# Latent-key cross-attention with layer norms, gating and a feed-forward row mixer

A Trainium2 kernel in raw Bass, and a series of changes to it. Each change is traced through the code, then its result is given.

The kernel runs 8 batches, each as 8 head pairs of 13 key-tile steps, with every engine's queue written out and ordered by counting semaphores. In each step the tensor engine writes transposed scores into one of two banks of ps_s, the scalar engine takes their exponential, and the tensor engine later multiplies high and low parts of the probabilities by the keys in k3 into ps_o. Meanwhile neighbouring pairs and batches are served: maxima go through ps_m to the vector engine, and queries, the row of negated maxima, turned contexts, turned keys and projections share the single bank ps_x. On the tensor engine, take_x guards ps_x by awaiting the count stored in free, which shows that the previous occupant has been read. The gpsimd engine builds the rotated keys of the next batch in k3 under the semaphore prep, and the sync queue moves the queries and loads.

## The inputs

The reference program's inputs, by name, type and shape:

~~~text
x: float32 [8, 256, 256]
ctx_512: float32 [8, 1601, 64]
L0_xattn_Wq: float32 [2048, 256]
L0_xattn_w_kc_q: float32 [16, 128, 192]
L0_xattn_w_kc_kv: float32 [16, 128, 64]
L0_xattn_W_qr: float32 [16, 192, 64]
L0_xattn_W_kr: float32 [16, 64, 64]
L0_xattn_Wo: float32 [256, 2048]
L0_ffn_in_gamma: float32 [256]
L0_ffn_in_beta: float32 [256]
L0_ffn_agg_w: float32 [256, 256]
L0_ffn_agg_b: float32 [256]
L0_ffn_pn_gamma: float32 [256]
L0_ffn_pn_beta: float32 [256]
L0_ffn_d1_w: float32 [256, 1024]
L0_ffn_d1_b: float32 [1024]
L0_ffn_d2_w: float32 [1024, 256]
L0_ffn_d2_b: float32 [256]
L0_ffn_bc_w: float32 [256, 256]
L0_ffn_bc_b: float32 [256]
L0_ffn_gate_w: float32 [256, 256]
L0_ffn_gate_b: float32 [256]
L0_ffn_out_gamma: float32 [256]
L0_ffn_out_beta: float32 [256]
~~~

## The kernel

This version passes the check below. Parts that the changes do not touch are left out, as marked.

~~~python
from contextlib import ExitStack
import numpy as np
import concourse.bass as bass
from concourse import mybir
F32 = mybir.dt.float32
F16 = mybir.dt.float16
BF16 = mybir.dt.bfloat16
ALU = mybir.AluOpType
ACT = mybir.ActivationFunctionType
AX = mybir.AxisListType
B, S, DM = 8, 256, 256
L, DC = 1601, 64
H, DK, DCQ, DR = 16, 128, 192, 64
HID = 1024
HB = HID // 128
K_STEPS = 4
NP = H // 2
QW = 2 * S
KT = 13
TB = NP * KT
LAST = L - 128 * (KT - 1)
LP = 128 * KT
ST = S // 128
XB = ST * DM
SC = 16.0
LAG = 6
MX_OPS = 9
LO_D = (2, 5, 8, 10, 12)
LO_P = tuple(t for t in range(KT) if t not in LO_D)
PV_STEPS = {t: (t - LAG,) for t in range(LAG + 2, KT)}
PV_STEPS[LAG + 1] = (0, 1)
KC = 162
ONE, LOW, FACTOR = DC, DC + 1, 2 * DC + 1
OW = 2 * DC + 1
PREP_OPS = 6
RAW_DMAS = 2
QQ_DMAS = 16 * 6
POST_OPS = 13
FFN_DMAS = 15
def build_xattn_ffn(nc, x, kv, cos_n, sin_n, ident_in, sel_in, wq, wkcq_t, wkckv, wqr, wkr_t, wo_t,
                    in_gamma, in_beta, agg_w, agg_b, pn_gamma, pn_beta, d1_w, d1_b, d2_w, d2_b,
                    bc_w, bc_b, gate_w, gate_b, out_gamma, out_beta, out):
    with ExitStack() as ctx:
        def sb(name, shape, dt=F32):
            return ctx.enter_context(nc.sbuf_tensor(name, shape, dt))
        def sem(name):
            return ctx.enter_context(nc.semaphore(name))
        xs = sb("xs", [128, B * XB])
# ... lines 49 to 80 left out
        z = sb("z", [128, ST, DM])
        gw = sb("gw", [128, 2, DM])
        gb = sb("gb", [128, DM])
        stats = sb("stats", [128, ST, 6])
        mv = sb("mv", [128, ST, 2])
# ... lines 86 to 102 left out
        d2s = xnt[:, 2 * HID:4 * HID].rearrange("p (t m) -> p t m", t=HB)
        aggs, bcs = sb("aggs", [128, 2, DM]), sb("bcs", [128, 2, DM])
        ogs, obs = sb("ogs", [128, DM]), sb("obs", [128, DM])
        ig8, ib8, pg8, pb8, ab8, db8, bb8 = (sb(k, [B, DM]) for k in ("ig8", "ib8", "pg8", "pb8", "ab8", "db8", "bb8"))
        d1bs = sb("d1bs", [128, HB])
        sels = sb("sels", [B, B, 128])
        u_all = big[:, 0:B * XB]
        th, v8, w8 = (sb(k, [B, DM]) for k in ("th", "v8", "w8"))
# ... lines 111 to 114 left out
        ps_m = ctx.enter_context(nc.psum_tensor("ps_m", [128, 3, 512], F32))
        ps_s = ctx.enter_context(nc.psum_tensor("ps_s", [128, 2, 512], F32))
        ps_o = ctx.enter_context(nc.psum_tensor("ps_o", [128, 2, 512], F32))
        ps_x = ctx.enter_context(nc.psum_tensor("ps_x", [128, 512], F32))
        ps_oh = ps_o[:, :, 0:ST * OW].rearrange("p h (s c) -> p h s c", s=ST)
        ps_xh = ps_x[:, :].bitcast(F16)
        in_x = [sem(f"in_x{i}") for i in range(B // 2)]
        in_small, in_wa, in_wb, in_wc, in_tab, in_raw, in_gate, in_ffn, in_row = (
            sem(s) for s in ("in_small", "in_wa", "in_wb", "in_wc", "in_tab", "in_raw", "in_gate", "in_ffn", "in_row"))
        pads, dve_const = sem("pads"), sem("dve_const")
        fold, fold_copied = sem("fold"), sem("fold_copied")
        ln, ln_dev, xn_done, xt_done, xt_copied = (sem(s) for s in ("ln", "ln_dev", "xn_done", "xt_done", "xt_copied"))
        prep, kt_done, kt_copied = sem("prep"), sem("kt_done"), sem("kt_copied")
        q_done, qh_done, ql_done = sem("q_done"), sem("qh_done"), sem("ql_done")
        in_qq = [sem("in_qq0"), sem("in_qq1")]
        mx_done, mx_read, negm_done = sem("mx_done"), sem("mx_read"), sem("negm_done")
# ... lines 131 to 143 left out
        def key_cols(t):
            return slice(128 * t, 128 * t + (128 if t < KT - 1 else LAST))
        def probs(t):
            return pr[:, t, :] if t < KT - 1 else pr_last[:, :]
        def probs_hi(t):
            return probs(t).bitcast(BF16)[:, 1::2]
        def probs_lo(t):
            return plo_all[:, t * QW:(t + 1) * QW] if t < KT - 1 else plo_last[:, :]
        def make_low(eng, t, done):
            r = 128 if t < KT - 1 else LAST
            eng.tensor_tensor(probs_lo(t)[0:r, :], probs(t)[0:r, :], probs_hi(t)[0:r, :], ALU.subtract).then_inc(done, 1)
        def batches(eng, batch):
            batch(0, 0)
            with eng.Fori(0, (B - 2) // 2) as i:
                batch(i * 2 + 1, 1)
                batch(i * 2 + 2, 0)
            batch(B - 1, 1)
        def first(n):
            return isinstance(n, int) and n == 0
        def last(n):
            return isinstance(n, int) and n == B - 1
        @block.sync
        def _(sp):
            sp.dma_start(ident[:, :], ident_in).then_inc(in_small, 16)
            xv = xs[:, :].rearrange("p (b s m) -> p b s m", b=B, s=ST)
            for b in range(0, B, 2):
                sp.dma_start(xv[:, b:b + 2], x[b:b + 2].rearrange("b (s p) m -> p b s m", p=128)).then_inc(in_x[b // 2], 16)
            def load_keys(n):
                sp.dma_start(raw[:, 0:KT - 1, :], kv[n, 0:128 * (KT - 1), :].rearrange("(t p) d -> p t d", p=128)).then_inc(in_raw, 16)
                sp.dma_start(raw[0:LAST, KT - 1, :], kv[n, 128 * (KT - 1):L, :]).then_inc(in_raw, 16)
            sp.dma_start(sinn[:, :, :].rearrange("p t d -> p (t d)"), sin_n).then_inc(in_tab, 16)
            sp.dma_start(cosn[:, :, :].rearrange("p t d -> p (t d)"), cos_n).then_inc(in_tab, 16)
            sp.wait_ge(pads, 1)
            load_keys(0)
            sp.dma_start(wos, wo_t.rearrange("(h k) m -> k h m", k=DK)).then_inc(in_wc, 16)
            sp.dma_start(wkckvs, wkckv.rearrange("h k d -> k h d")).then_inc(in_wc, 16)
            def move_queries(p, g):
                sp.wait_ge(qh_done, g + 1)
                sp.wait_ge(ql_done, g + 1)
                if not (isinstance(g, int) and g < 4):
                    sp.wait_ge(st_done, g * KT - 3 * KT)
                d, r = qq[p % 4], p % 2
                for h in range(2):
                    for j in range(2):
                        sp.dma_start(d[0:64, j, h * S:(h + 1) * S], q_hi[r][64 * h:64 * h + 64, :]).then_inc(in_qq[r], 16)
                    sp.dma_start(d[64:128, 0, h * S:(h + 1) * S], q_lo[r][64 * h:64 * h + 64, :]).then_inc(in_qq[r], 16)
            move_queries(0, 0)
            move_queries(1, 1)
            sp.dma_start(gw[:, :, :], gate_w.rearrange("(t p) m -> p t m", p=128)).then_inc(in_gate, 16)
            sp.dma_start(gb[:, :], gate_b.partition_broadcast(128)).then_inc(in_gate, 16)
            for dst, src in ((aggs, agg_w), (bcs, bc_w)):
                sp.dma_start(dst[:, :, :], src.rearrange("(t p) m -> p t m", p=128)).then_inc(in_ffn, 16)
            for dst, src in ((ogs, out_gamma), (obs, out_beta)):
                sp.dma_start(dst[:, :], src.partition_broadcast(128)).then_inc(in_ffn, 16)
            for dst, src in ((ig8, in_gamma), (ib8, in_beta), (pg8, pn_gamma), (pb8, pn_beta), (ab8, agg_b), (db8, d2_b), (bb8, bc_b)):
                sp.dma_start(dst[:, :], src.partition_broadcast(B)).then_inc(in_ffn, 16)
            sp.dma_start(d1bs[:, :], d1_b).then_inc(in_ffn, 16)
            sp.dma_start(sels[:, :, :], sel_in).then_inc(in_ffn, 16)
            def batch(n, par):
                if not last(n):
                    sp.wait_ge(prep, (n + 1) * PREP_OPS)
                    load_keys(n + 1)
                for p in range(NP - 2 if last(n) else NP):
                    move_queries((p + 2) % NP, n * NP + p + 2)
            batches(sp, batch)
            sp.wait_ge(q_done, B * NP)
            for dst, src in ((d1s, d1_w), (d2s, d2_w)):
                sp.dma_start(dst, src.rearrange("(t p) m -> p t m", p=128)).then_inc(in_ffn, 16)
            sp.wait_ge(post, (B - 1) * POST_OPS + 4)
            sp.dma_start(th[:, :], xs[127:128, :].rearrange("p (b s m) -> p b s m", b=B, s=ST)[:, :, ST - 1, :]).then_inc(in_row, 16)
            for b in range(B):
                sp.wait_ge(final, b + 1)
                sp.dma_start(out[b].rearrange("(s p) m -> p s m", p=128),
                             gates[:, b * XB:(b + 1) * XB].rearrange("p (s m) -> p s m", s=ST)).then_inc(stored, 16)
            sp.wait_ge(stored, 16 * B)
        @block.gpsimd
        def _(pool):
            def keys(n, par, k):
                if k == 0:
                    pool.wait_ge(in_raw, n * (16 * RAW_DMAS) + 16 * RAW_DMAS)
                    if first(n):
                        pool.wait_ge(in_tab, 32)
                        pool.wait_ge(pads, 13)
                else:
                    pool.wait_ge(prep, n * PREP_OPS + k)
                ops = (
                    (rot[:, :, 0:32], raw[:, :, 32:64], sinn[:, :, 0:32], ALU.mult),
                    (rot[:, :, 32:64], raw[:, :, 0:32], sinn[:, :, 32:64], ALU.mult),
                    (raw[:, :, :], raw[:, :, :], cosn[:, :, :], ALU.mult),
                    (k3[par][:, :, 0:DC], raw[:, :, :], rot[:, :, :], ALU.add),
                    (raw[:, :, :], raw[:, :, :], rot[:, :, :], ALU.add),
                    (k3[par][:, :, LOW:LOW + DC], raw[:, :, :], k3[par][:, :, 0:DC], ALU.subtract),
                )
                pool.tensor_tensor(*ops[k]).then_inc(prep, 1)
            for k in range(PREP_OPS):
                keys(0, 0, k)
            when = {1: (0, 1), 2: (2, 3), 3: (4, 5)}
            def batch(n, par):
                for p in range(NP):
                    for t in LO_P:
                        pool.wait_ge(p_done, n * TB + (p * KT + t + 1))
                        make_low(pool, t, lo_p)
                    if not last(n):
                        for k in when.get(p, ()):
                            keys(n + 1, 1 - par, k)
            batches(pool, batch)
            pool.wait_ge(pv_done, B * TB)
            pool.wait_ge(post, B * POST_OPS)
            for i in range(B * ST):
                pool.tensor_scalar(u_all[:, i * DM:(i + 1) * DM], xs[:, i * DM:(i + 1) * DM], mean_all[:, i:i + 1],
                                   rs_all[:, i:i + 1], ALU.subtract, ALU.mult).then_inc(u_ready, 1)
            pool.wait_ge(u_ready, B * ST)
            pool.wait_ge(in_ffn, 16 * FFN_DMAS)
            pool.wait_ge(in_row, 16)
            for i in range(B * ST):
                c = slice(i * DM, (i + 1) * DM)
                pool.tensor_tensor(xs[:, c], xs[:, c], obs[:, :], ALU.add).then_inc(xb_ready, 1)
            for b in range(B):
                c = slice(b * XB, (b + 1) * XB)
                pool.wait_ge(mixed, b + 1)
                pool.tensor_tensor(gates[:, c], gates[:, c], u_all[:, c], ALU.add).then_inc(added, 1)
            pool.wait_ge(xb_ready, B * ST)
            for b in range(B):
                c = slice(b * XB, (b + 1) * XB)
                pool.wait_ge(scaled, b + 1)
                pool.tensor_tensor(gates[:, c], gates[:, c], xs[:, c], ALU.add).then_inc(final, 1)
        @block.scalar
        def _(act):
            for i, (dst, r) in enumerate(((wkcq1, slice(0, 128)), (wkcq2, slice(128, DCQ)))):
                act.dma_start(dst[0:r.stop - r.start], wkcq_t[:, r, :].rearrange("h q k -> q h k")).then_inc(in_wa, 16)
                act.dma_start((wqr1, wqr2)[i][0:r.stop - r.start], wqr[:, r, :].rearrange("h q r -> q h r")).then_inc(in_wa, 16)
            act.dma_start(wqs, wq.rearrange("(h k) m -> k h m", k=DK)).then_inc(in_wb, 16)
            act.dma_start(wkrs, wkr_t.rearrange("g r c -> r g c")).then_inc(in_wb, 16)
            def copy(out_, in_, **kw):
                return act.activation(out_, in_, ACT.Copy, **kw)
            def flat(ap):
                return ap.rearrange("p a b -> p (a b)")
            act.wait_ge(ln, 3)
            act.activation(sd_f[:, :], ve_f[:, :], ACT.Sqrt).then_inc(ln_dev, 1)
            for b in range(B):
                act.wait_ge(xt_done, b + 1)
                copy(xnt[:, :].rearrange("p (t q) -> p t q", t=2)[:, :, b * S:(b + 1) * S],
                     (ps_x[:, :] if b % 2 else ps_o[:, 0, :]).rearrange("p (t q) -> p t q", t=2)).then_inc(xt_copied, 1)
            for i in range(2):
                act.wait_ge(fold, i + 1)
# ... lines 289 to 296 left out
            def high_part(p, g):
                act.wait_ge(q_done, g + 1)
                copy(q_hi[p % 2][:, :], ps_x[:, 0:S], scale=SC).then_inc(qh_done, 1)
            def copy_keys(n, par, i):
                act.wait_ge(kt_done, n * 4 + (i + 1))
                c = slice(0, 1024) if i % 2 == 0 else slice(1024, LP)
                d = k_hi[par] if i < 2 else k_lo[par]
                r = 128 if i < 2 else 96
                copy(d[0:r, c], ps_xh[0:r, 0:c.stop - c.start]).then_inc(kt_copied, 1)
            def copy_row(p, g):
                act.wait_ge(mrow_done, g + 1)
                copy(qq[p % 4][64:65, 1, :], ps_x[64:65, :], scale=1.0 / SC).then_inc(mrow_copied, 1)
            def copy_low_keys_part(g):
                act.wait_ge(pv_done, g * KT + KT)
                copy(kl_part[:, :, :, :], ps_oh[:, :, :, LOW:OW]).then_inc(kl_copied, 1)
            def copy_ctx(par, p, g):
                act.wait_ge(ct_done, g + 1)
                copy(ctx_n[par][:, p, :], ps_x[:, 0:S]).then_inc(ct_copied, 1)
            act.wait_ge(pads, 13)
            high_part(0, 0)
            high_part(1, 1)
            for i in range(4):
                copy_keys(0, 0, i)
            for i in range(4):
                act.wait_ge(fold, 10 + i + 1)
                copy(flat(nw[:, 2 * i:2 * i + 2, :]), (ps_s[:, 0, :], ps_s[:, 1, :], ps_o[:, 0, :], ps_o[:, 1, :])[i]).then_inc(fold_copied, 1)
            copy_row(0, 0)
            def batch(n, par):
                for p in range(NP):
                    g = n * NP + p
                    started = not (first(n) and p == 0)
                    for t in range(KT):
                        G = n * TB + (p * KT + t)
                        if t == LAG and started:
                            copy_low_keys_part(g - 1)
                        act.wait_ge(st_done, G + 1)
                        if started:
                            act.wait_ge(pv_done, G + 1 - KT)
                        r = 128 if t < KT - 1 else LAST
                        act.activation(probs(t)[0:r, :], ps_s[0:r, (p * KT + t) % 2, :], ACT.Exp, scale=1.0 / SC).then_inc(p_done, 1)
                        if t == 2 and not last(n) and p in (5, 6):
                            copy_keys(n + 1, 1 - par, p - 4)
                        if t == 5 and not (last(n) and p >= NP - 2):
                            act.wait_ge(in_qq[p % 2], n * (QQ_DMAS * 4) + QQ_DMAS * (p // 2 + 1))
                            high_part(p, g + 2)
                        if t == 8 and started:
                            copy_ctx(par if p else 1 - par, (p - 1) % NP, g - 1)
                        if t == 10 and not (last(n) and p == NP - 1):
                            copy_row(p + 1, g + 1)
                        if t == 12 and not last(n) and p in (4, 6):
                            copy_keys(n + 1, 1 - par, 0 if p == 4 else 3)
                        if not first(n):
                            if p == 2 and t == 4:
                                deviation(n - 1)
                            if p == 3 and t == 12:
                                copy_ut(n - 1)
                            if p == 6 and t == 3:
                                gate(n - 1)
            def deviation(m):
                act.wait_ge(post, m * POST_OPS + 7)
                act.activation(sd[:, :], ve[:, :], ACT.Sqrt).then_inc(dev_done, 1)
            def copy_ut(m):
                act.wait_ge(ut_done, m + 1)
                copy(ut[:, :, :], ps_x[:, :].rearrange("p (t q) -> p t q", t=2)).then_inc(ut_copied, 1)
            def gate(m):
                act.wait_ge(post, m * POST_OPS + 13)
                act.activation(gates[:, bass.ds(m * XB, XB)], z[:, :, :].rearrange("p s m -> p (s m)"),
                               ACT.Tanh, scale=0.5).then_inc(gate_out, 1)
            batches(act, batch)
# ... lines 366 to 383 left out
        def _(pe):
            pe.wait_ge(in_small, 16)
            for b in range(B):
# ... lines 387 to 389 left out
                for mt in range(2):
                    for st in range(ST):
                        c = mt * S + st * 128
                        mm = pe.transpose((ps_x[:, c:c + 128] if b % 2 else ps_o[:, 0, c:c + 128]),
                                          xn[b % 2][:, st, 128 * mt:128 * mt + 128], ident[:, :])
                mm.then_inc(xt_done, 1)
# ... lines 396 to 405 left out
                bank = (ps_m[:, 0, :], ps_m[:, 1, :], ps_m[:, 2, :], ps_o[:, 1, :])[p // 2]
                for h in range(2):
                    mm = pe.matmul(bank[64 * h:64 * h + 64, (p % 2) * DM:(p % 2 + 1) * DM], bw[:, 2 * p + h, :], wqs[:, 2 * p + h, :],
                                   start=True, stop=True)
                if p % 2:
                    mm.then_inc(fold, 1)
            pe.wait_ge(xt_copied, B)
            pe.wait_ge(fold_copied, 6)
            for mt in range(2):
                for p in range(NP):
                    bank = (ps_s[:, 0, :], ps_s[:, 1, :], ps_o[:, 0, :], ps_x[:, :])[mt * 2 + p // 4]
                    mm = pe.matmul(bank[:, (p % 4) * 128:(p % 4 + 1) * 128], m1t[:, p, 128 * mt:128 * mt + 128], wkrs[:, p, :],
                                   start=True, stop=True)
                    if p % 4 == 3:
                        mm.then_inc(fold, 1)
            def queries(n, p, g):
                for mt in range(2):
                    mm = pe.matmul(ps_x[:, 0:S], mw[:, mt, p * 128:(p + 1) * 128], xnt[:, bass.ds(n * S + mt * B * S, S)],
                                   start=(mt == 0), stop=(mt == 1))
                mm.then_inc(q_done, 1)
            def keys_turned(n, par, i):
                pe.wait_ge(prep, n * PREP_OPS + PREP_OPS)
                for t in range(8) if i % 2 == 0 else range(8, KT):
                    c = (t % 8) * 128
                    if i < 2:
                        pe.transpose(ps_xh[:, c:c + 128], k3[par][:, t, 0:128], identh[:, :])
                        mm = pe.transpose(ps_xh[DC:128, c:c + 128], k3[par][:, t, 0:DC], identh[:, :])
                    else:
                        mm = pe.transpose(ps_xh[0:96, c:c + 128], k3[par][:, t, LOW:LOW + 96], identh[:, :])
                mm.then_inc(kt_done, 1)
            def maxima(par, p, g, j):
                if j < 8:
                    a = (j // 2) * 128
                    q = qq[p % 4][:, 0, a:a + 128]
                    for c in ((0, 1) if j % 2 == 0 else (2,)):
                        mm = pe.matmul(ps_m[:, c, :], q, k_hi[par][:, c * 512:(c + 1) * 512], start=True, stop=True)
                else:
                    for i in range(4):
                        mm = pe.matmul(ps_m[:, 2, i * LAST:(i + 1) * LAST], qq[p % 4][:, 0, i * 128:(i + 1) * 128],
                                       k_hi[par][:, L - LAST:L], start=True, stop=True)
                mm.then_inc(mx_done, 1)
            def max_row(g):
                pe.wait_ge(negm_done, g + 1)
                for i in range(4):
                    mm = pe.matmul(ps_x[64:65, i * 128:(i + 1) * 128], negm[:, i:i + 1], identb[:, :], start=True, stop=True)
                mm.then_inc(mrow_done, 1)
            pe.wait_ge(fold_copied, 10)
            pe.wait_ge(dve_const, 2)
            queries(0, 0, 0)
            pe.wait_ge(ql_done, 1)
            queries(0, 1, 1)
            pe.wait_ge(ql_done, 2)
            for i in range(4):
                keys_turned(0, 0, i)
                pe.wait_ge(kt_copied, i + 1)
            pe.wait_ge(in_qq[0], QQ_DMAS)
            pe.wait_ge(in_wc, 32)
            for j in range(MX_OPS):
                if j == 8:
                    pe.wait_ge(mx_read, 8)
# ... lines 466 to 477 left out
            def p_kv(n, par, p, t):
                g = n * NP + p
                pe.wait_ge(p_done, g * KT + (t + 1))
                for lo in range(2):
# ... lines 482 to 485 left out
                    for q in range(4):
                        lhs = (probs_lo(t) if lo else probs_hi(t))[:, q * 128:(q + 1) * 128]
                        w = DC + 1 if lo else OW
                        o = (q % 2) * OW
                        mm = pe.matmul(ps_o[:, q // 2, o:o + w], lhs, k3[par][:, t, 0:w],
                                       start=(t == 0 and not lo and q % 2 == 0), stop=(t == KT - 1 and lo == 1),
                                       skip_group_check=True)
                mm.then_inc(pv_done, 1)
            def ctx_turned(g):
                pe.wait_ge(ctx_done, g + 1)
                for st in range(ST):
                    mm = pe.transpose(ps_x[:, st * 128:st * 128 + 128], ctx_m[:, st, :, :].rearrange("p h d -> p (h d)"), ident[:, :])
                mm.then_inc(ct_done, 1)
            def project(par, m):
                for st in range(ST):
                    for p in range(NP):
                        mm = pe.matmul(ps_x[:, st * DM:(st + 1) * DM], ctx_n[par][:, p, st * 128:st * 128 + 128], nw[:, p, :],
                                       start=(p == 0), stop=(p == NP - 1))
                mm.then_inc(proj_done, 1)
            def transpose_u(m):
                pe.wait_ge(post, m * POST_OPS + 10)
                for mt in range(2):
                    for st in range(ST):
                        mm = pe.transpose(ps_x[:, mt * S + st * 128:mt * S + st * 128 + 128], u[:, st, 128 * mt:128 * mt + 128],
                                          ident[:, :])
                mm.then_inc(ut_done, 1)
            def gate_mm(m):
                pe.wait_ge(ut_copied, m + 1)
                pe.wait_ge(in_gate, 32)
                for st in range(ST):
                    for mt in range(2):
                        mm = pe.matmul(ps_x[:, st * DM:(st + 1) * DM], ut[:, mt, st * 128:st * 128 + 128], gw[:, mt, :],
                                       start=(mt == 0), stop=(mt == 1))
                mm.then_inc(gate_done, 1)
            def batch(n, par):
                m = n - 1
                free = (mrow_copied, n * NP + 1)
                def take_x(after):
                    nonlocal free
                    pe.wait_ge(*free)
                    free = after
                for p in range(NP):
                    g = n * NP + p
                    started = not (first(n) and p == 0)
                    ahead = not (last(n) and p == NP - 1)
                    for t in range(KT):
                        j = p * KT + t
                        c = key_cols(t)
                        r = c.stop - c.start
                        if t == 0:
                            pe.wait_ge(mrow_copied, g + 1)
                            if p == 0 and not first(n):
                                pe.wait_ge(kt_copied, n * 4 + 4)
                        if not (first(n) and j < 2):
                            pe.wait_ge(p_done, n * TB + (j - 1))
                        pe.matmul(ps_s[0:r, j % 2, :], k_hi[par][:, c], qq[p % 4][:, 0, :], start=True, stop=False)
                        pe.matmul(ps_s[0:r, j % 2, :], k_lo[par][:, c], qq[p % 4][0:96, 1, :], start=False, stop=True).then_inc(st_done, 1)
                        if ahead and t < MX_OPS:
                            if t == 0:
                                pe.wait_ge(in_qq[(p + 1) % 2], n * (QQ_DMAS * 4) + QQ_DMAS * ((p + 1) // 2 + 1))
                                if p == NP - 1:
                                    pe.wait_ge(kt_copied, n * 4 + 6)
                            pe.wait_ge(mx_read, g * MX_OPS + MX_OPS + (t - 1 if t not in (0, 1, 8) else {0: -2, 1: 0, 8: 8}[t]))
                            maxima(par if p < NP - 1 else 1 - par, p + 1, g + 1, t)
                        if t == 2 and not last(n) and p in (5, 6):
                            take_x((kt_copied, n * 4 + (4 + p - 3)))
                            keys_turned(n + 1, 1 - par, p - 4)
                        if t == 5 and not (last(n) and p >= NP - 2):
                            take_x((ql_done, g + 3))
                            queries(n if p < NP - 2 else n + 1, (p + 2) % NP, g + 2)
                        if t == 8 and started:
                            take_x((ct_copied, g))
                            ctx_turned(g - 1)
                        if t == 10 and ahead:
                            take_x((mrow_copied, g + 2))
                            max_row(g + 1)
                        if t == 12:
                            if p == 1 and not first(n):
                                take_x((post, m * POST_OPS + 4))
                                project(1 - par, m)
                            elif p == 3 and not first(n):
                                take_x((ut_copied, m + 1))
                                transpose_u(m)
                            elif p == 5 and not first(n):
                                take_x((post, m * POST_OPS + 13))
                                gate_mm(m)
                            elif p in (4, 6) and not last(n):
                                i = 0 if p == 4 else 3
                                take_x((kt_copied, n * 4 + (4 + i + 1)))
                                keys_turned(n + 1, 1 - par, i)
                        if t < LAG:
                            if started:
                                if p:
                                    p_kv(n, par, p - 1, t + KT - LAG)
                                else:
                                    p_kv(n - 1, 1 - par, NP - 1, t + KT - LAG)
                        for tt in PV_STEPS.get(t, ()):
# ... lines 583 to 595 left out
            pe.wait_ge(post, B * POST_OPS)
            pe.wait_ge(in_ffn, 16 * FFN_DMAS)
            def turn(k, src):
                pe.wait_ge(tr_in, k + 1)
                for mt in range(2):
                    mm = pe.transpose(ps_x[:, mt * B:(mt + 1) * B], src[:, 128 * mt:128 * mt + 128], ident[0:B, 0:B])
                mm.then_inc(tr8, 1)
                pe.wait_ge(trc8, k + 1)
            def rows(w):
                for mt in range(2):
                    mm = pe.matmul(ps_o[0:B, 0, 0:DM], tt[:, mt, :], w[:, mt, :], start=(mt == 0), stop=(mt == 1))
                mm.then_inc(lin8, 1)
            turn(0, w8)
            rows(aggs)
            for k in range(K_STEPS):
                turn(k + 1, w8)
# ... lines 612 to 620 left out
            turn(K_STEPS + 1, th)
            rows(bcs)
            pe.wait_ge(tr_in, K_STEPS + 3)
            for b in range(B):
                if b >= 2:
                    pe.wait_ge(mixed, b - 1)
                pe.matmul(ps_s[:, b % 2, 0:DM], sels[:, b, :], v8[:, :], start=True, stop=True).then_inc(spread, 1)
        @block.vector
        def _(dve):
            def pad(ap, value, after=0):
                if after:
                    dve.wait_ge(pads, after)
                dve.memset(ap, value).then_inc(pads, 1)
# ... lines 634 to 666 left out
            def low_part(p, g):
                dve.wait_ge(qh_done, g + 1)
                dve.scalar_tensor_tensor(q_lo[p % 2][:, :], ps_x[:, 0:S], SC, q_hi[p % 2][:, :], ALU.mult,
                                         ALU.subtract).then_inc(ql_done, 1)
            def read_maxima(g, j):
                dve.wait_ge(mx_done, g * MX_OPS + (j + 1))
                if j == 8:
                    o, i = mx[:, 8:12], ps_m[:, 2, 0:4 * LAST].rearrange("p (i k) -> p i k", i=4)
                elif j % 2:
                    o, i = mx[:, 4 + j // 2:5 + j // 2], ps_m[:, 2, :]
                else:
                    o, i = mx[:, j // 2:j // 2 + 1], ps_m[:, 0:2, :].rearrange("p a b -> p (a b)")
                dve.tensor_reduce(o, i, AX.X, ALU.max).then_inc(mx_read, 1)
            def negate_max(g):
                dve.wait_ge(mx_read, g * MX_OPS + MX_OPS)
                if not (isinstance(g, int) and g == 0):
                    dve.wait_ge(mrow_done, g)
                with nc.allow_low_precision("a shift that cancels in the softmax"):
                    dve.tensor_reduce(negm[:, :], mx[:, :].rearrange("p (k i) -> p i k", k=3), AX.X, ALU.max,
                                      negate=True).then_inc(negm_done, 1)
            def low_probs(g, t):
                dve.wait_ge(p_done, g * KT + (t + 1))
                make_low(dve, t, lo_d)
            def normalise(g):
                dve.wait_ge(kl_copied, g + 1)
                dve.reciprocal(inv[:, :, :], ps_oh[:, :, :, ONE]).then_inc(inv_done, 1)
                dve.tensor_tensor(ctx_r[:, :, :, :].rearrange("p s h d -> p h s d"), ps_oh[:, :, :, 0:DC], kl_part[:, :, :, :],
                                  ALU.add).then_inc(ctx_read, 1)
                dve.wait_ge(inv_done, g + 1)
                dve.wait_ge(ctx_read, g + 1)
                if not (isinstance(g, int) and g == 0):
                    dve.wait_ge(ct_done, g)
                dve.tensor_tensor(ctx_m[:, :, :, :].rearrange("p s h d -> p h s d"), ctx_r[:, :, :, :].rearrange("p s h d -> p h s d"),
                                  inv[:, :, :].unsqueeze(3).to_broadcast([128, 2, ST, DC]), ALU.mult).then_inc(ctx_done, 1)
# ... lines 701 to 715 left out
            def post_b(m):
                o = m * POST_OPS
                dve.wait_ge(dev_done, m + 1)
                dve.reciprocal(rs[:, :], sd[:, :]).then_inc(post, 1)
                dve.wait_ge(post, o + 8)
                for st in range(ST):
                    dve.tensor_scalar(u[:, st, :], u[:, st, :], mv[:, st, 0:1], rs[:, st:st + 1],
                                      ALU.subtract, ALU.mult).then_inc(post, 1)
                dve.tensor_copy(mean_all[:, bass.ds(m * ST, ST)], mv[:, :, 0]).then_inc(post, 1)
                dve.tensor_copy(rs_all[:, bass.ds(m * ST, ST)], rs[:, :]).then_inc(post, 1)
            def post_c(m):
                dve.wait_ge(gate_done, m + 1)
                dve.wait_ge(in_gate, 32)
                dve.tensor_tensor(z[:, :, :], ps_x[:, :].rearrange("p (s m) -> p s m", s=ST),
                                  gb[:, :].unsqueeze(1).to_broadcast([128, ST, DM]), ALU.add).then_inc(post, 1)
            low_part(0, 0)
            low_part(1, 1)
            for j in range(MX_OPS):
                read_maxima(0, j)
            negate_max(0)
            def batch(n, par):
                for p in range(NP):
                    g = n * NP + p
                    started = not (first(n) and p == 0)
                    ahead = not (last(n) and p == NP - 1)
                    for t in range(KT):
                        if t == LAG and started:
                            normalise(g - 1)
                        if t < MX_OPS and ahead:
                            read_maxima(g + 1, t)
                        if t == 6 and not (last(n) and p >= NP - 2):
                            dve.wait_ge(in_qq[p % 2], n * (QQ_DMAS * 4) + QQ_DMAS * (p // 2 + 1))
                            low_part(p, g + 2)
                        if t == 9 and ahead:
                            negate_max(g + 1)
                        if t == 0 and started and KT - 1 in LO_D:
                            low_probs(g - 1, KT - 1)
                        if t and t - 1 in LO_D:
                            low_probs(g, t - 1)
                        if not first(n):
                            if p == 2 and t == 1:
                                post_a(n - 1)
                            if p == 3 and t == 4:
                                post_b(n - 1)
                            if p == 6 and t == 0:
                                post_c(n - 1)
# ... lines 762 to 769 left out
            def link(ins):
                nonlocal done
                done += 1
                ins.then_inc(t_dve, 1)
                dve.wait_ge(t_dve, done)
            def norm8(k, dst, src, eps, gamma=None, beta=None):
                link(dve.bn_stats(st8[:, :], src[:, :]))
                link(dve.bn_aggr(mv8[:, :], st8[:, :]))
                dve.tensor_scalar(ve8[:, :], mv8[:, 1:2], eps, None, ALU.add).then_inc(var8, 1)
                dve.wait_ge(dev8, k + 1)
                link(dve.reciprocal(rs8[:, :], sd8[:, :]))
                link(dve.tensor_scalar(dst[:, :], src[:, :], mv8[:, 0:1], rs8[:, 0:1], ALU.subtract, ALU.mult))
                if gamma is not None:
                    link(dve.tensor_tensor(dst[:, :], dst[:, :], gamma, ALU.mult))
                    dve.tensor_tensor(dst[:, :], dst[:, :], beta, ALU.add).then_inc(tr_in, 1)
            def turned(k):
                dve.wait_ge(tr8, k + 1)
                dve.tensor_copy(tt[:, :, :].rearrange("p t b -> p (t b)"), ps_x[:, 0:2 * B]).then_inc(trc8, 1)
            dve.wait_ge(in_row, 16)
            dve.wait_ge(in_ffn, 16 * FFN_DMAS)
            norm8(0, v8, th, 1e-5)
            norm8(1, w8, v8, 1e-6, ig8[:, :], ib8[:, :])
# ... lines 792 to 794 left out
            for k in range(K_STEPS):
# ... lines 796 to 799 left out
                dve.tensor_tensor(hp[:, :, :], ps_s[:, 0, 0:HB * B].rearrange("p (t b) -> p t b", b=B),
                                  d1bs[:, :].unsqueeze(2).to_broadcast([128, HB, B]), ALU.add).then_inc(pre8, 1)
                dve.wait_ge(lin8, 2 * k + 3)
                ins = dve.tensor_tensor(th[:, :], ps_o[0:B, 0, 0:DM], th[:, :], ALU.add)
# ... lines 804 to 808 left out
            dve.wait_ge(lin8, 2 * K_STEPS + 2)
            dve.tensor_tensor(v8[:, :], ps_o[0:B, 0, 0:DM], bb8[:, :], ALU.add).then_inc(tr_in, 1)
            dve.wait_ge(gate_out, B)
            def stats_of(b):
                dve.wait_ge(added, b + 1)
                for i in range(b * ST, (b + 1) * ST):
                    dve.bn_stats(st_f[:, i, :], gates[:, i * DM:(i + 1) * DM]).then_inc(t_dve, 1)
# ... lines 816 to 834 left out
            for b in range(B):
                g3 = gates[:, b * XB:(b + 1) * XB].rearrange("p (s m) -> p s m", s=ST)
                dve.wait_ge(normed, ST * (b + 1))
                dve.tensor_tensor(g3, g3, ogs[:, :].unsqueeze(1).to_broadcast([128, ST, DM]), ALU.mult).then_inc(scaled, 1)
def _rope_constants():
    f4 = np.float32
    inv = f4(1) / np.power(f4(10000), np.arange(0, DC, 2, dtype=f4) / f4(DC))
    freqs = np.arange(L, dtype=f4)[:, None] * inv[None, :]
    sin = np.repeat(np.sin(freqs), 2, axis=-1)
    cos = np.repeat(np.cos(freqs), 2, axis=-1)
    sin = np.concatenate([-sin[:, :DC // 2], sin[:, DC // 2:]], axis=1)
    return sin, cos
def _by_tile(table):
    padded = np.zeros((LP, DC), np.float32)
    padded[:L] = table
    return np.ascontiguousarray(padded.reshape(KT, 128, DC).transpose(1, 0, 2).reshape(128, KT * DC))
def kernel(**inputs):
# ... lines 852 to 873 left out
    args = {k: nc.dram_tensor(f"{k}_dram", v.shape, mybir.dt.from_np(v.dtype), kind="ExternalInput").ap() for k, v in laid.items()}
    out = nc.dram_tensor("out_dram", (B, S, DM), F32, kind="ExternalOutput").ap()
# ... lines 876 to 879 left out
~~~

## The check

Each version is built for the chip and then run in the instruction-level simulator with its race detector on. The run must end, and the outputs must be finite and agree with the reference within bounds. A version can fail by a data race (a PSUM bank conflict among them), a semaphore race, a deadlock, NaN or inf, wrong values, a read of memory that it has not written, or a refusal by the build. The simulator fills memory that was never written with NaN and refuses most reads of bytes that still belong to an earlier tile.

## Change 1, to the kernel above

~~~diff
--- before.py
+++ after.py
@@ -556,7 +556,7 @@
                         if t == 8 and started:
                             take_x((ct_copied, g))
                             ctx_turned(g - 1)
-                        if t == 10 and ahead:
+                        if t == 11 and ahead:
                             take_x((mrow_copied, g + 2))
                             max_row(g + 1)
                         if t == 12:
~~~

On the tensor engine, the call of max_row for the next head pair moves from step 10 to step 11 of each pair, with its take_x call. Two things are to be checked: whether max_row at step 11 and copy_row at step 10 can both proceed without a cycle of waits, and whether ps_x passes from ctx_turned through max_row to the step-12 user with each occupant copied out first.

On the scalar queue, copy_row(p + 1, g + 1) stands behind the exponential of step 10 and awaits `mrow_done` at g + 2. The tensor engine's step 11 first issues its scores behind `pe.wait_ge(p_done, n * TB + (j - 1))`, which covers exponentials through step 9. max_row then awaits `negm_done` at g + 2, raised by negate_max at the vector engine's step 9 after the nine reads of steps 0 to 8. The scores of step 12 need exponentials through step 10. All of these stand ahead of copy_row, so no circle of waits closes.

ctx_turned at step 8 leaves free as `(ct_copied, g)`, a count that copy_ctx raises when it has read ps_x. In the first pair, which has no ctx_turned, free is (ql_done, 3), raised by low_part after high_part. The take_x at step 11 awaits that count and stores `(mrow_copied, g + 2)`. The user at step 12, or the next caller of take_x where step 12 has none, awaits that count, which copy_row raises after its read. Each occupant is therefore copied out first.

Verdict: it passes the check.

Result: the version passed the check.

## Change 2, to the kernel above

~~~diff
--- before.py
+++ after.py
@@ -24,7 +24,8 @@
 XB = ST * DM
 SC = 16.0
 LAG = 6
-MX_OPS = 9
+MX_OPS = 13
+EARLY = 3
 LO_D = (2, 5, 8, 10, 12)
 LO_P = tuple(t for t in range(KT) if t not in LO_D)
 PV_STEPS = {t: (t - LAG,) for t in range(LAG + 2, KT)}
~~~

The change raises MX_OPS from 9 to 13 and adds a constant EARLY that no printed line uses. Two things are to be checked: whether maxima and read_maxima, for every j below MX_OPS, leave in mx the maxima that negate_max needs, and whether the mx_read count awaited by negate_max at step 9 is reached by reads issued before it on the vector queue.

In maxima, every j of 8 or more takes the else branch: four matmuls into `ps_m[:, 2, i * LAST:(i + 1) * LAST]`, 260 columns of bank 2. With 13 operations, j = 8 to 12 all write there. read_maxima for j = 8 reduces those columns once `mx_done` counts nine for the pair. The write for j = 9 would have to await nine reads, but the step loop's offset `t - 1` gives 8 at t = 9, which is reads 0 to 7. The loop before the batches prints `pe.wait_ge(mx_read, 8)` for j == 8, again reads 0 to 7.

So the tensor engine writes j = 9 into bank 2 while the vector engine may still be reducing j = 8. The Trainium skill's page "PSUM — Partial Sum Buffer" calls two engines in one bank and quadrant at once a collision.

negate_max at step 9 awaits thirteen reads of the pair, while only ten stand before it on the vector queue, so it would block on its own queue. The read for j = 8 stands ahead of it, so the unordered access to ps_m is met first.

Verdict: it fails with a data race.

Result: the version failed with a data race.

~~~text
PsumBankConflict: PSUM bank conflict (core 0): DVE READ(ps_m) and the earlier PE WRITE(ps_m) both use PSUM bank 2, partitions 0-31, and nothing orders them: the earlier instruction is PE instruction #175 and engine DVE is only synchronized with PE instructions through #171. Two engines may not access one 2048-byte PSUM bank within the same 32-partition quadrant at the same time, reads included and whether or not their bytes overlap (here partitions 0-127 on PE and 0-127 on DVE): the bank is one single-ported RAM per partition and the hardware does not arbitrate. On trn2 the NEFF runs to completion and NRT reports TRAINIUM_NC_ERROR_TYPE_PSUM_COLLISION (NRT_EXEC_COMPLETED_WITH_ERR, code 1004), a colliding read can return corrupted data and a colliding Activation or DVE write is mostly dropped; measured for every pairing of a PE write, an Activation read or write and a DVE read or write in one block, clean across quadrants and across banks. Order the two with a semaphore wait, or put them on different banks. (neuron-cc's scheduler fences such pairs, in a pass concourse does not run; Tile serializes the accesses to each PSUM bank.)
[cut]
~~~

## Change 3, to the kernel above

~~~diff
--- before.py
+++ after.py
@@ -186,6 +186,8 @@
                 for h in range(2):
                     for j in range(2):
                         sp.dma_start(d[0:64, j, h * S:(h + 1) * S], q_hi[r][64 * h:64 * h + 64, :]).then_inc(in_qq[r], 16)
+                sp.wait_ge(ql_done, g + 1)
+                for h in range(2):
                     sp.dma_start(d[64:128, 0, h * S:(h + 1) * S], q_lo[r][64 * h:64 * h + 64, :]).then_inc(in_qq[r], 16)
             move_queries(0, 0)
             move_queries(1, 1)
@@ -334,9 +336,9 @@
                             act.wait_ge(pv_done, G + 1 - KT)
                         r = 128 if t < KT - 1 else LAST
                         act.activation(probs(t)[0:r, :], ps_s[0:r, (p * KT + t) % 2, :], ACT.Exp, scale=1.0 / SC).then_inc(p_done, 1)
-                        if t == 2 and not last(n) and p in (5, 6):
+                        if t == 6 and not last(n) and p in (5, 6):
                             copy_keys(n + 1, 1 - par, p - 4)
-                        if t == 5 and not (last(n) and p >= NP - 2):
+                        if t == 3 and not (last(n) and p >= NP - 2):
                             act.wait_ge(in_qq[p % 2], n * (QQ_DMAS * 4) + QQ_DMAS * (p // 2 + 1))
                             high_part(p, g + 2)
                         if t == 8 and started:
~~~

The change splits the transfers in move_queries around another wait on ql_done, and on the scalar engine moves copy_keys from step 2 to 6 and high_part from step 5 to 3. Two things are to be checked: whether move_queries keeps the in_qq counts its waiters expect, and whether high_part and copy_keys can complete against the tensor engine's order of keys_turned and queries through ps_x.

Each move_queries call issues four copies from q_hi and two from q_lo. Six transfers of 16 make 96, which is `QQ_DMAS`, all on `in_qq[r]` as before the split. The inserted `sp.wait_ge(ql_done, g + 1)` repeats a wait at the head of the same function, so the counts still hold.

Take batch 0, pair 5, so g = 5. On the tensor engine, keys_turned at step 2 takes ps_x and leaves free as (kt_copied, 6). Queries at step 5 await that count in take_x. `kt_copied` stands at 5: four copies before the loop and one at step 12 of pair 4. The sixth is copy_keys, now at the scalar engine's step 6. The scalar queue reaches step 3 first, where high_part(5, 7) awaits `q_done` at 8. That count stands at 7: two before the loop and one from each of pairs 0 to 4.

The eighth comes from the queries held at step 5. They await copy_keys, copy_keys stands behind high_part, and high_part awaits the queries. Neither engine moves again.

Verdict: it deadlocks.

Result: the version deadlocked.

~~~text
DeadlockException: Deadlock detected!
simulate(): machine quiescent with 55 timeline(s) still parked — deadlock:
  core 0 I-13308: parked on SemWait { wait: SyncWait { sync_type: semaphore, id: 140, ant_name: Some("kl_copied"), wait_mode: sem_ge_imm, wait_value: Some(5), wait_reg: None }, receive_overhead_ns: 7 }
  core 0 I-13309: parked on DeviceAcquire { device: Engine { engine: DVE, component: WAIT_STAGE }, role: OTHER, parts: DeviceParts { mask: 65535, mode: 0 } }
  core 0 I-13312: parked on DeviceAcquire { device: Engine { engine: DVE, component: WAIT_STAGE }, role: OTHER, parts: DeviceParts { mask: 65535, mode: 0 } }
  core 0 I-150: parked on SemWait { wait: SyncWait { sync_type: semaphore, id: 126, ant_name: Some("qh_done"), wait_mode: sem_ge_imm, wait_value: Some(8), wait_reg: None }, receive_overhead_ns: 0 }
[cut]
~~~

## Change 4, to the kernel above

~~~diff
--- before.py
+++ after.py
@@ -341,7 +341,7 @@
                             high_part(p, g + 2)
                         if t == 8 and started:
                             copy_ctx(par if p else 1 - par, (p - 1) % NP, g - 1)
-                        if t == 10 and not (last(n) and p == NP - 1):
+                        if t == 11 and not (last(n) and p == NP - 1):
                             copy_row(p + 1, g + 1)
                         if t == 12 and not last(n) and p in (4, 6):
                             copy_keys(n + 1, 1 - par, 0 if p == 4 else 3)
~~~

On the scalar engine, copy_row for the next head pair moves from step 10 to step 11, after that step's exponential. Two things are to be checked: whether ps_x keeps the row written by max_row until copy_row has read it, and whether every tensor-engine wait on mrow_copied can be met without the scalar engine needing work queued behind that wait.

At step 10 the tensor engine calls `take_x((mrow_copied, g + 2))` and max_row writes partition 64 of ps_x. The users of ps_x in the step loop stand at t == 2, 5, 8, 10 and 12, each after take_x, so step 11 writes nothing there. The user at step 12, or the next caller if there is none, awaits `mrow_copied` at g + 2. At a batch boundary `free = (mrow_copied, n * NP + 1)` is that same number. In the printed lines only copy_row raises it, after reading `ps_x[64:65, :]`, so the row is kept.

The tensor engine awaits that count at step 12 and at t == 0 of the next pair. On the scalar queue copy_row follows the exponential of step 11. This one needs `st_done` at 13g + 12, from the scores of step 11, and `pv_done` at 13(g - 1) + 12, from p_kv of the previous pair's tile 11 at step 4. The scores of step 11 and step 12 need exponentials through steps 9 and 10. `mrow_done` comes from step 10. None of this needs the exponential of step 12, the first work behind copy_row.

Verdict: it passes the check.

Result: the version passed the check.

## Change 5, to the kernel above

~~~diff
--- before.py
+++ after.py
@@ -189,16 +189,6 @@
                     sp.dma_start(d[64:128, 0, h * S:(h + 1) * S], q_lo[r][64 * h:64 * h + 64, :]).then_inc(in_qq[r], 16)
             move_queries(0, 0)
             move_queries(1, 1)
-            sp.dma_start(gw[:, :, :], gate_w.rearrange("(t p) m -> p t m", p=128)).then_inc(in_gate, 16)
-            sp.dma_start(gb[:, :], gate_b.partition_broadcast(128)).then_inc(in_gate, 16)
-            for dst, src in ((aggs, agg_w), (bcs, bc_w)):
-                sp.dma_start(dst[:, :, :], src.rearrange("(t p) m -> p t m", p=128)).then_inc(in_ffn, 16)
-            for dst, src in ((ogs, out_gamma), (obs, out_beta)):
-                sp.dma_start(dst[:, :], src.partition_broadcast(128)).then_inc(in_ffn, 16)
-            for dst, src in ((ig8, in_gamma), (ib8, in_beta), (pg8, pn_gamma), (pb8, pn_beta), (ab8, agg_b), (db8, d2_b), (bb8, bc_b)):
-                sp.dma_start(dst[:, :], src.partition_broadcast(B)).then_inc(in_ffn, 16)
-            sp.dma_start(d1bs[:, :], d1_b).then_inc(in_ffn, 16)
-            sp.dma_start(sels[:, :, :], sel_in).then_inc(in_ffn, 16)
             def batch(n, par):
                 if not last(n):
                     sp.wait_ge(prep, (n + 1) * PREP_OPS)
@@ -237,6 +227,16 @@
                 pool.tensor_tensor(*ops[k]).then_inc(prep, 1)
             for k in range(PREP_OPS):
                 keys(0, 0, k)
+            pool.dma_start(gw[:, :, :], gate_w.rearrange("(t p) m -> p t m", p=128)).then_inc(in_gate, 16)
+            pool.dma_start(gb[:, :], gate_b.partition_broadcast(128)).then_inc(in_gate, 16)
+            for dst, src in ((aggs, agg_w), (bcs, bc_w)):
+                pool.dma_start(dst[:, :, :], src.rearrange("(t p) m -> p t m", p=128)).then_inc(in_ffn, 16)
+            for dst, src in ((ogs, out_gamma), (obs, out_beta)):
+                pool.dma_start(dst[:, :], src.partition_broadcast(128)).then_inc(in_ffn, 16)
+            for dst, src in ((ig8, in_gamma), (ib8, in_beta), (pg8, pn_gamma), (pb8, pn_beta), (ab8, agg_b), (db8, d2_b), (bb8, bc_b)):
+                pool.dma_start(dst[:, :], src.partition_broadcast(B)).then_inc(in_ffn, 16)
+            pool.dma_start(d1bs[:, :], d1_b).then_inc(in_ffn, 16)
+            pool.dma_start(sels[:, :, :], sel_in).then_inc(in_ffn, 16)
             when = {1: (0, 1), 2: (2, 3), 3: (4, 5)}
             def batch(n, par):
                 for p in range(NP):
@@ -424,7 +424,7 @@
                                    start=(mt == 0), stop=(mt == 1))
                 mm.then_inc(q_done, 1)
             def keys_turned(n, par, i):
-                pe.wait_ge(prep, n * PREP_OPS + PREP_OPS)
+                pe.wait_ge(prep, n * PREP_OPS + (PREP_OPS - 2 if i < 2 else PREP_OPS))
                 for t in range(8) if i % 2 == 0 else range(8, KT):
                     c = (t % 8) * 128
                     if i < 2:
~~~

The change moves the gate and feed-forward parameter loads from the sync queue to the gpsimd queue after the first keys calls, and lowers the prep count that keys_turned awaits for i < 2. Two things are to be checked: whether waits on in_gate and in_ffn still cover every moved load, and whether the lower prep count orders keys_turned after all writes to the k3 columns it reads.

The moved loads raise `in_gate` twice by 16, and its waiters ask for 32. On `in_ffn` they number 2 + 2 + 7 + 1 + 1 = 13, and the loads of d1s and d2s on the sync queue make 15. Waiters ask for `16 * FFN_DMAS`, the sum of all increments on both queues, so the count awaited includes every load.

The gpsimd operations of keys raise `prep` one by one. The fourth writes `k3[par][:, :, 0:DC]` and the sixth writes `k3[par][:, :, LOW:LOW + DC]`, columns 65 to 128. For i < 2 the first transpose reads `k3[par][:, t, 0:128]`, thus columns 65 to 127 as well. The new wait asks for n * 6 + 4, which is met when the fourth operation ends, while the sixth is two counts later. In the opening batch the tensor engine can read k3 while gpsimd still writes those columns, and nothing orders the two.

On a chip the result would stand, since those columns reach only partitions that the second transpose overwrites; the race rule is broken all the same.

Verdict: it fails with a data race.

Result: the version failed with a data race.

~~~text
RaceCondition: Single-core race (core 0)
READ(k3_0) without proper synchronization with prior op WRITE(k3_0) which is Pool instruction #11, but this READ is only synchronized with Pool instructions through #9.
Prior Instruction I-533 :  PL TensorTensor wait:S[prep]>=5 out=[dt.float16@k3_0_set+65:[[2106, 128], [162, 13], [1, 64]]] in=[dt.float32@raw_set:[[832, 128], [1, 832]], dt.float16@k3_0_set:[[2106, 128], [162, 13], [1, 64]]] op=AluOpType.subtract  update:S[prep]++1
Current Instruction I-3935 :  PE Matmult wait:S[prep]>=4 out=[dt.float16@ps_x_set:[[1024, 128], [1, 128]]] in=[dt.float16@identh_set:[[128, 128], [1, 128]], dt.float16@k3_0_set:[[2106, 128], [1, 128]]] start_tensor_calc=True stop_tensor_calc=True is_transpose=True tile_size=(128, 128) tile_position=(0, 0) 
~~~

## Change 6, to the kernel above

~~~diff
--- before.py
+++ after.py
@@ -424,7 +424,7 @@
                                    start=(mt == 0), stop=(mt == 1))
                 mm.then_inc(q_done, 1)
             def keys_turned(n, par, i):
-                pe.wait_ge(prep, n * PREP_OPS + PREP_OPS)
+                pe.wait_ge(prep, n * PREP_OPS + (PREP_OPS - 2 if i < 2 else PREP_OPS))
                 for t in range(8) if i % 2 == 0 else range(8, KT):
                     c = (t % 8) * 128
                     if i < 2:
~~~

In keys_turned, the tensor engine's wait on prep for i < 2 is lowered by two counts, while the wait for the other two values of i stays unchanged. Two things are to be checked: whether the new count follows every write to the k3[par] columns that the i < 2 transposes read, and whether ps_xh holds only finished high-part keys when copy_keys reads it.

For batch n the six gpsimd operations of keys bring `prep` from n * 6 to n * 6 + 6. The fourth writes `k3[par][:, :, 0:DC]`, columns 0 to 63. The sixth writes `k3[par][:, :, LOW:LOW + DC]`, and with LOW = 65 that is columns 65 to 128. For i < 2 the loop first transposes `k3[par][:, t, 0:128]`, whose columns 65 to 127 belong to the sixth operation. The lowered wait is met at n * 6 + 4, when the fifth and sixth may still be to come. The read and that write of k3 are unordered, already in the first batch's keys.

In ps_xh, partitions 0 to 63 receive columns 0 to 63. `ps_xh[DC:128, c:c + 128]` is then overwritten from columns 0 to 63 before `kt_done` rises, and the Trainium skill's page "TensorE: Matmul & The Clock Gate" says matmuls complete in program order. copy_keys thus reads only finished high parts, and a chip's values would survive. The race detector still finds a read of k3 with no wait after its writer.

Verdict: it fails with a data race.

Result: the version failed with a data race.

~~~text
RaceCondition: Single-core race (core 0)
READ(k3_0) without proper synchronization with prior op WRITE(k3_0) which is Pool instruction #11, but this READ is only synchronized with Pool instructions through #9.
Prior Instruction I-548 :  PL TensorTensor wait:S[prep]>=5 out=[dt.float16@k3_0_set+65:[[2106, 128], [162, 13], [1, 64]]] in=[dt.float32@raw_set:[[832, 128], [1, 832]], dt.float16@k3_0_set:[[2106, 128], [162, 13], [1, 64]]] op=AluOpType.subtract  update:S[prep]++1
Current Instruction I-3935 :  PE Matmult wait:S[prep]>=4 out=[dt.float16@ps_x_set:[[1024, 128], [1, 128]]] in=[dt.float16@identh_set:[[128, 128], [1, 128]], dt.float16@k3_0_set:[[2106, 128], [1, 128]]] start_tensor_calc=True stop_tensor_calc=True is_transpose=True tile_size=(128, 128) tile_position=(0, 0) 
~~~
